# A change to a kernel

A Trainium2 kernel in Tile for eight cores. Each change is traced through the code before it is run; then its result is given, and at the end why.

## The inputs

From the reference program:

~~~python
kernel_name = 'mk_seq_preln_d1_jaxref_r4_24bb2b'
~~~

The reference program's inputs, by name, type and shape, before any split over the cores:

~~~text
L0_attn_x: bfloat16 [2, 2048, 256]
L0_attn_Wq: bfloat16 [256, 256]
L0_attn_Wk: bfloat16 [64, 256]
L0_attn_Wv: bfloat16 [64, 256]
L0_attn_Wg: bfloat16 [64, 256]
L0_attn_Wo: bfloat16 [256, 256]
L0_attn_q_gain: bfloat16 [16]
L0_attn_lambda_param: bfloat16 [16]
L0_ffn_gate_w: bfloat16 [16, 256]
L0_ffn_gate_b: bfloat16 [16]
L0_ffn_We1: bfloat16 [16, 256, 128]
L0_ffn_be1: bfloat16 [16, 128]
L0_ffn_We2: bfloat16 [16, 128, 256]
L0_ffn_be2: bfloat16 [16, 256]
L0_ffn_We3: bfloat16 [16, 256, 128]
L0_ffn_be3: bfloat16 [16, 128]
L0_ffn_ws1: bfloat16 [256, 256]
L0_ffn_bs1: bfloat16 [256]
L0_ffn_ws2: bfloat16 [256, 256]
L0_ffn_bs2: bfloat16 [256]
L0_ffn_ws3: bfloat16 [256, 256]
L0_ffn_bs3: bfloat16 [256]
~~~

## The kernel

This version passes the check below. Parts that the changes do not touch are left out, as marked.

~~~python
import math
import ml_dtypes
import numpy as np
import concourse.bass as bass
from concourse import mybir
from concourse.kernels.custom_comms.mesh import (
    tile_mesh_allgather_device,
    tile_mesh_alltoall_device,
)
F = mybir.dt.float32
B = mybir.dt.bfloat16
AF = mybir.ActivationFunctionType
ALU = mybir.AluOpType
AX = mybir.AxisListType
RG = [list(range(8))]
S = 2048
D = 256
NT = S // 128
# ... lines 19 to 25 left out
        "L0_attn_Wk": (heads, None),
        "L0_attn_Wv": (heads, None),
        "L0_attn_Wg": (heads, None),
        "L0_attn_q_gain": (heads,),
        "L0_attn_lambda_param": (heads,),
    }
def _tables():
    bf = ml_dtypes.bfloat16
    angles = (np.arange(0, 16, 2, dtype=np.float32) / np.float32(16)) * np.float32(math.pi)
    pos = np.arange(S, dtype=np.float32)
    radius = np.float32(1.0) / (np.float32(1.0) + pos[:, None] * np.float32(0.01))
    ang = (pos[:, None] * angles[None, :].astype(np.float32)).astype(np.float32)
    cos = radius * np.cos(ang.astype(np.float64)).astype(np.float32)
    sin = radius * np.sin(ang.astype(np.float64)).astype(np.float32)
    cc = np.concatenate([cos, cos], 1).reshape(NT, 128, 16).transpose(1, 0, 2)
    ss = np.concatenate([sin, -sin], 1).reshape(NT, 128, 16).transpose(1, 0, 2)
    rot = np.stack([cc, ss], 2).astype(np.float32)
    k = np.arange(128)
    ident = np.eye(128, dtype=np.float32)
    cmask = np.where(k[:, None] <= k[None, :], np.float32(3e38), np.float32(0))
    cst = np.concatenate([ident, cmask], 1).astype(bf)
    iblk = np.zeros((64, 4, 256), np.float32)
# ... lines 48 to 59 stand in the diff
    T = {k: nc.inline_tensor(v, name="tbl_" + k) for k, v in _tables().items()}
    x = ins["L0_attn_x"]
    I32 = mybir.dt.int32
    SC = 1.0 / math.sqrt(8.0)
    ISSUE = object()
    def rsqrt(pool, xin, shape, nm):
        y = pool.tile(shape, F, name=nm + "y")
        a = pool.tile(shape, F, name=nm + "a")
        nc.vector.tensor_scalar(a[:].bitcast(I32), xin[:].bitcast(I32), 1, None, op0=ALU.logical_shift_right)
        nc.vector.tensor_scalar(y[:].bitcast(I32), a[:].bitcast(I32), -1.0, float(0x5F3759DF), op0=ALU.mult, op1=ALU.add)
        for _ in range(2):
            nc.vector.tensor_tensor(a[:], y[:], y[:], op=ALU.mult)
            nc.vector.scalar_tensor_tensor(a[:], a[:], -0.5, xin[:], op0=ALU.mult, op1=ALU.mult)
            nc.vector.scalar_tensor_tensor(y[:], a[:], 1.5, y[:], op0=ALU.add, op1=ALU.mult)
        return y
    with (
        tc.sbuf_pool(name="const", bufs=1) as cp,
        tc.sbuf_pool(name="work", bufs=2) as wp,
        tc.sbuf_pool(name="ppool", bufs=12) as pp,
        tc.psum_pool(name="ps_s", bufs=3) as ps_s,
        tc.psum_pool(name="ps_m", bufs=1) as ps_m,
        tc.tile_pool(name="dram", bufs=1, space=bass.MemoryType.DRAM) as dp,
# ... lines 82 to 97 stand in the diff
            turn["i"] += 1
            i = turn["i"] % 2
# ... lines 100 to 113 stand in the diff
        xt = []
        for g in range(4):
            xt.append(cp.tile([128, 4, D], B, name=f"x{g}"))
        nc.sync.dma_start(out=xt[0][:, 0:2, :], in_=x[0, 0:256, :].rearrange("(t p) d -> p t d", p=128))
        nc.sync.dma_start(out=wall[64:80, :], in_=ins["L0_attn_Wk"][:, :])
        nc.sync.dma_start(out=wall[80:96, :], in_=ins["L0_attn_Wv"][:, :])
        nc.scalar.dma_start(out=wall[96:112, :], in_=ins["L0_attn_Wg"][:, :])
        nc.scalar.dma_start(out=cst[:], in_=T["cst"][:, :])
        ident = cst[:, 0:128]
        cmask = cst[:, 128:256]
        rot = cp.tile([128, NT, 2, 16], F, name="rot")
        nc.gpsimd.dma_start(out=rot[:], in_=T["rot"][:, :, :, :])
        nc.sync.dma_start(out=xt[0][:, 2:4, :], in_=x[0, 256:512, :].rearrange("(t p) d -> p t d", p=128))
        gl = cp.tile([128, 24], B, name="gl")
        nc.scalar.dma_start(out=gl[:, 0:4], in_=ins["L0_attn_q_gain"][:].partition_broadcast(128))
        nc.scalar.dma_start(out=gl[:, 4:8], in_=ins["L0_attn_lambda_param"][:].partition_broadcast(128))
        km = cp.tile([128, 2], F, name="km")
        nc.scalar.dma_start(out=km[:], in_=T["km"][:, :])
        warm = cp.tile([1, 2], F, name="warm")
        nc.vector.memset(warm[:], 0.0)
        nc.scalar.activation(warm[:, 1:2], warm[:, 0:1], AF.Exp)
# ... lines 135 to 138 left out
        ystage = []
        for g in range(4):
            t = cp.tile([128, 4, 128], B, name=f"yst{g}")
            nc.sync.dma_start(
                out=t[:, :, 64:128],
                in_=x[0, 512 * g : 512 * g + 512, bass.ds(rof, 64)].rearrange("(t p) d -> p t d", p=128),
            )
            ystage.append(t)
        we1 = cp.tile([128, 18, 2, 128], B, name="we1")
        we3 = cp.tile([128, 18, 2, 128], B, name="we3")
        we2 = cp.tile([128, 18, D], B, name="we2")
        lr1 = cp.tile([128, 18, 128], B, name="lr1")
        lr3 = cp.tile([128, 18, 128], B, name="lr3")
        won = cp.tile([128, 2, D], B, name="won")
        nc.sync.dma_start(out=won[:], in_=ins["L0_attn_Wo"][:, :].rearrange("(c n) k -> n c k", c=2))
        woi = cp.tile([128, 4, D], B, name="woi")
        nc.sync.dma_start(out=woi[64:128, :, :], in_=T["iblk"][:, :, :])
        gwn = cp.tile([16, D], B, name="gwn")
        nc.sync.dma_start(out=gwn[:], in_=ins["L0_ffn_gate_w"][:, :])
        for wt, lr, a, s in ((we1, lr1, "L0_ffn_We1", "L0_ffn_ws1"), (we3, lr3, "L0_ffn_We3", "L0_ffn_ws3")):
            for c in range(2):
                nc.sync.dma_start(out=wt[:, 0:16, c, :], in_=ins[a][:, 128 * c : 128 * c + 128, :].rearrange("e d i -> d e i"))
                nc.sync.dma_start(out=wt[:, 16:18, c, :], in_=ins[s][128 * c : 128 * c + 128, :].rearrange("d (e i) -> d e i", e=2))
            nc.sync.dma_start(out=lr[:, 0:16, :], in_=ins[a][:, 255, :].partition_broadcast(128))
# ... lines 163 to 168 stand in the diff
        nc.sync.dma_start(out=gl[:, 8:24], in_=ins["L0_ffn_gate_b"][:].partition_broadcast(128))
        wsum = cp.tile([112, 1], F, name="wsum")
        nc.vector.tensor_reduce(wsum[:], wall[:], axis=AX.X, op=ALU.add)
        wmean = cp.tile([112, 1], F, name="wmean")
        nc.vector.tensor_scalar(wmean[:], wsum[:], 1.0 / D, None, op0=ALU.mult)
        wc = cp.tile([112, D], B, name="wc")
        nc.vector.tensor_scalar(wc[:], wall[:], wmean[:, 0:1], None, op0=ALU.subtract)
# ... lines 176 to 182 stand in the diff
        nc.vector.tensor_copy(gain5[:, 0:4], gl[:, 0:4])
        lam8 = cp.tile([128, 8], F, name="lam8")
        nc.vector.memset(lam8[:], 1.0)
        nc.vector.tensor_copy(lam8[:, 4:8], gl[:, 4:8])
        QT, KA, KB, V = [], [], [], []
        qtoks, ktoks = [], []
        for g in range(4):
            qtok = cp.tile([128, 4, 128], B, name=f"qtok{g}")
            ktok = cp.tile([128, 4, 128], B, name=f"ktok{g}")
            vt = cp.tile([128, 4, 2, 9], B, name=f"v{g}")
            nc.gpsimd.memset(qtok[:], 0.0)
            nc.gpsimd.memset(ktok[:], 0.0)
            nc.gpsimd.memset(ktok[:].rearrange("p t (h r) -> p t h r", h=4)[:, :, :, 16:18], 1.0)
            nc.gpsimd.memset(vt[:, :, :, 8:9], 1.0)
            qtoks.append(qtok)
            ktoks.append(ktok)
            V.append(vt)
            QT.append(cp.tile([128, 512], B, name=f"QT{g}"))
            KA.append(cp.tile([128, 512], B, name=f"KA{g}"))
            KB.append(cp.tile([128, 512], B, name=f"KB{g}"))
        def prologue(g, t0, nt, first):
            xg = xt[g]
            nm = f"{g}_{t0}"
            xT = wp.tile([128, 2, 4, 128], B, name="xT")
            qk = wp.tile([128, 4, 112], F, name="qk")
# ... lines 208 to 236 stand in the diff
            rt = rot[:, 4 * g + t0 : 4 * g + t0 + nt, :, :]
            cs = rt[:, :, 0, :].unsqueeze(2).broadcast_to([128, nt, 5, 16])
            sn = rt[:, :, 1, :].unsqueeze(2)
            nc.gpsimd.tensor_tensor(qa[:, 0:nt], qv, cs, op=ALU.mult)
            nc.gpsimd.tensor_tensor(qb[:, 0:nt, :, 0:8], qv[:, :, :, 8:16], sn[:, :, :, 0:8].broadcast_to([128, nt, 5, 8]), op=ALU.mult)
            nc.gpsimd.tensor_tensor(qb[:, 0:nt, :, 8:16], qv[:, :, :, 0:8], sn[:, :, :, 8:16].broadcast_to([128, nt, 5, 8]), op=ALU.mult)
            nc.gpsimd.tensor_tensor(qa[:, 0:nt], qa[:, 0:nt], qb[:, 0:nt], op=ALU.add)
            vr = wp.tile([128, nt, 6], F, name=f"vr{nt}")
            ss = wp.tile([128, nt, 5], F, name=f"ss{nt}")
            nc.vector.tensor_scalar(vr[:, :, 5:6], mv[:, 0:nt, 1:2], 1e-5, None, op0=ALU.add)
            nc.vector.tensor_reduce(ss[:], sq[:, 0:nt, :].rearrange("p t (h r) -> p t h r", h=5), axis=AX.X, op=ALU.add)
            nc.vector.scalar_tensor_tensor(vr[:, :, 0:5], vr[:, :, 5:6].broadcast_to([128, nt, 5]), 16 * EPS_F, ss[:], op0=ALU.mult, op1=ALU.add)
# ... lines 249 to 285 stand in the diff
            ss = [ps_s.tile([128, 2, 512], F, name=f"s_{ci}_{j}_{hp}", tag="s") for hp in range(2)]
            for c in range(2):
                K = (KA if c == 0 else KB)[j // 4]
                for h in (2, 3, 0, 1):
                    nc.tensor.matmul(
                        ss[h // 2][:, h % 2, c * w : c * w + w],
                        K[32 * h : 32 * h + 32, kk],
                        QT[g][32 * h : 32 * h + 32, qs],
                        start=True,
# ... lines 295 to 316 stand in the diff
                        qb = (qlo - q0) // 128 + i
                        o = c * w + 128 * i
                        nc.tensor.matmul(
                            pvv[:, qb, c * 4 + h, :],
                            ps[h // 2][:, h % 2, o : o + 128],
                            V[j // 4][:, j % 4, c, :],
                            start=False,
                            stop=True,
                            skip_group_check=True,
                        )
        rcvs = {}
        def finish_chunk(ci, pvv):
            g, t0 = ci // 2, 2 * (ci % 2)
            rec = wp.tile([128, 2, 8, 1], F, name="rec")
            nc.vector.reciprocal(rec[:], pvv[:, :, :, 8:9])
            nc.vector.tensor_tensor(rec[:, :, :, 0], rec[:, :, :, 0], lam8[:].unsqueeze(1).broadcast_to([128, 2, 8]), op=ALU.mult)
            a = wp.tile([128, 2, 8, 8], F, name="a")
            nc.vector.tensor_tensor(a[:], pvv[:, :, :, 0:8], rec[:].broadcast_to([128, 2, 8, 8]), op=ALU.mult)
# ... lines 335 to 343 stand in the diff
                hf = ci % 2
                nc.vector.tensor_copy(snds[g][:, 4 * hf : 4 * hf + 4, :].rearrange("p s t -> p (s t)"), py[:, 0:256])
                if hf == 0:
                    return
                f, sd, hb = g, snds[g], 64
            else:
                sd = cp.tile([128, 8, 32], B, name=f"snd{ci}")
                nc.vector.tensor_copy(sd[:].rearrange("p s t -> p (s t)"), py[:, 0:256])
                f, hb = ci - 3, 32
            rcv = cp.tile([128, 8, hb], B, name=f"rcv{ci}")
            tile_mesh_alltoall_device(tc, rcv[:], sd[:], replica_groups=RG, stream="yx")
# ... lines 355 to 392 stand in the diff
            hb = C // 8
# ... lines 394 to 409 stand in the diff
            nc.vector.bn_stats(st[:], x2[:])
            mv = wp.tile([n, 2], F, name=f"mv2{n}")
            nc.vector.bn_aggr(mv[:], st[:])
            ve = wp.tile([n, 1], F, name=f"ve2{n}")
            nc.vector.tensor_scalar(ve[:], mv[:, 1:2], 1e-5, None, op0=ALU.add)
# ... lines 415 to 531 stand in the diff
                nc.sync.dma_start(
# ... lines 533 to 561 stand in the diff
            if ci not in pvs:
                pv = pvbank[:, 256 * (ci % 2) : 256 * (ci % 2) + 256]
                nc.vector.memset(pv[:, 0:144], 0.0)
# ... lines 565 to 590 stand in the diff
~~~

## The check

Each version is built for the chip and then run in the instruction-level simulator with its race detector on. The run must end, and the outputs must be finite and agree with the reference within bounds. A version can fail by a data race, a semaphore race, a deadlock, NaN or inf, wrong values, a read of memory that it has not written, or a refusal by the build. The simulator fills memory that was never written with NaN and refuses most reads of bytes that still belong to an earlier tile. Tile gives a tile its slot at its first write; tiles of one tag take their slots in the order in which the code first writes them, while other ready work may be reordered; a deadlock over slots is found when the kernel is built.

## Change 1, to the kernel above

~~~diff
--- before.py
+++ after.py
@@ -48,12 +48,15 @@
     for r in range(4):
         for i in range(64):
             iblk[i, r, 64 * r + i] = 1
+    sel = np.zeros((16, 16, 128), np.float32)
+    for e in range(16):
+        sel[e, e, :] = 1
     km = np.zeros((128, 2), np.float32)
     for p in range(128):
         q = p % 32
         km[p, 0] = 1.0 if (q < 8 or q == 16) else 0.0
         km[p, 1] = 1.0 if (8 <= q < 16 or q == 17) else 0.0
-    return dict(rot=np.ascontiguousarray(rot), cst=cst, iblk=iblk.astype(bf), km=km)
+    return dict(sel=sel.astype(bf), rot=np.ascontiguousarray(rot), cst=cst, iblk=iblk.astype(bf), km=km)
 def kernel(tc, ins, outs):
     nc = tc.nc
     out = outs[0]
@@ -82,16 +85,7 @@
     ):
         pvbank = ps_m.tile([128, 512], F, name="pvbank")
         mbank = ps_m.tile([128, 512], F, name="mbank")
-        turn = {"i": 0, "last": None}
-        def chain(inst):
-            if turn["last"] is not None:
-                tc.add_manual_dep(
-                    inst.ins,
-                    turn["last"].name,
-                    mybir.DependencyInfo(mybir.DependencyClass.NoSync, mybir.DependencyReason.DATA),
-                    reason="accumulation groups of one bank stay apart",
-                )
-            turn["last"] = inst.ins
+        turn = {"i": 0}
         def slot(name, s=False):
             if s:
                 return ps_s.tile([128, 1024], F, name=name, tag="s")[:, 0:256]
@@ -100,14 +94,6 @@
             return mbank[:, 256 * i : 256 * i + 256]
         def slotb(name, s=False):
             return slot(name, s).bitcast(B)
-        def mm(in_s, *args, **kw):
-            i = nc.tensor.matmul(*args, **kw)
-            if not in_s:
-                chain(i)
-        def tr(in_s, *args):
-            i = nc.tensor.transpose(*args)
-            if not in_s:
-                chain(i)
         wall = cp.tile([112, D], B, name="wall")
         nc.scalar.dma_start(out=wall[0:64, :], in_=ins["L0_attn_Wq"][:, :])
         cst = cp.tile([128, 256], B, name="cst")
@@ -163,6 +149,8 @@
             nc.sync.dma_start(out=lr[:, 16:18, :], in_=ins[s][255, :].rearrange("(e i) -> e i", e=2).partition_broadcast(128))
         nc.sync.dma_start(out=we2[:, 0:16, :], in_=ins["L0_ffn_We2"][:, :, :].rearrange("e i d -> i e d"))
         nc.sync.dma_start(out=we2[:, 16:18, :], in_=ins["L0_ffn_ws2"][:, :].rearrange("(e i) d -> i e d", e=2))
+        sel = cp.tile([16, 16, 128], B, name="sel")
+        nc.sync.dma_start(out=sel[:], in_=T["sel"][:, :, :])
         be2 = cp.tile([17, D], B, name="be2")
         nc.sync.dma_start(out=be2[0:16, :], in_=ins["L0_ffn_be2"][:, :])
         nc.sync.dma_start(out=be2[16:17, :], in_=ins["L0_ffn_bs2"][:].rearrange("(o d) -> o d", o=1))
@@ -176,7 +164,7 @@
         wT = cp.tile([128, 2, 112], B, name="wT")
         pw = slotb("pw", True)
         for c in range(2):
-            tr(True, pw[:, 128 * c : 128 * c + 112], wc[:, 128 * c : 128 * c + 128], ident[0:112, 0:112])
+            nc.tensor.transpose(pw[:, 128 * c : 128 * c + 112], wc[:, 128 * c : 128 * c + 128], ident[0:112, 0:112])
         nc.vector.tensor_copy(wT[:], pw[:, 0:256].rearrange("p (c o) -> p c o", c=2)[:, :, 0:112])
         gain5 = cp.tile([128, 5], F, name="gain5")
         nc.vector.memset(gain5[:], 1.0)
@@ -208,29 +196,40 @@
             sq = wp.tile([128, 4, 80], F, name="sq")
             st = wp.tile([128, 4, 6], F, name="st")
             mv = wp.tile([128, 4, 2], F, name="mv")
-            for u in range(0, nt, 2):
+            us = range(0, nt, 2)
+            yield len(us), 0
+            pxs = []
+            for u in us:
                 px = slotb(f"px{nm}_{u}", first)
                 for i in range(2):
                     for c in range(2):
                         o = (c * 2 + i) * 128
-                        tr(first, px[:, o : o + 128], xg[:, t0 + u + i, 128 * c : 128 * c + 128], ident)
+                        nc.tensor.transpose(px[:, o : o + 128], xg[:, t0 + u + i, 128 * c : 128 * c + 128], ident)
+                pxs.append(px)
+            yield None
+            for u, px in zip(us, pxs):
                 nc.vector.tensor_copy(xT[:, :, u : u + 2, :], px.rearrange("p (c t n) -> p c t n", c=2, t=2))
-                yield
+            for t in range(nt):
+                nc.vector.bn_stats(st[:, t, :], xg[:, t0 + t, :])
+                nc.vector.bn_aggr(mv[:, t, :], st[:, t, :])
+            yield len(us), 0
+            pqs = []
+            for u in us:
                 pq = slot(f"pq{nm}_{u}", first)
                 pqv = pq[:, 0:224].rearrange("p (t o) -> p t o", t=2)
                 for i in range(2):
                     for c in range(2):
-                        mm(first, pqv[:, i, :], xT[:, c, u + i, :], wT[:, c, :], start=(c == 0), stop=(c == 1))
+                        nc.tensor.matmul(pqv[:, i, :], xT[:, c, u + i, :], wT[:, c, :], start=(c == 0), stop=(c == 1))
+                pqs.append(pqv)
+            yield None
+            for u, pqv in zip(us, pqs):
                 if first:
                     nc.scalar.copy(qk[:, u : u + 2, :], pqv)
                     nc.scalar.activation(sq[:, u : u + 2, :], pqv[:, :, 0:80], AF.Square)
                 else:
                     nc.vector.tensor_copy(qk[:, u : u + 2, :], pqv)
-                    nc.gpsimd.tensor_tensor(sq[:, u : u + 2, :], qk[:, u : u + 2, 0:80], qk[:, u : u + 2, 0:80], op=ALU.mult)
-                for i in range(2):
-                    nc.vector.bn_stats(st[:, u + i, :], xg[:, t0 + u + i, :])
-                    nc.vector.bn_aggr(mv[:, u + i, :], st[:, u + i, :])
-                yield
+            if not first:
+                nc.gpsimd.tensor_tensor(sq[:, 0:nt, :], qk[:, 0:nt, 0:80], qk[:, 0:nt, 0:80], op=ALU.mult)
             qa = wp.tile([128, 4, 5, 16], F, name="qa")
             qb = wp.tile([128, 4, 5, 16], F, name="qb")
             qv = qk[:, 0:nt, 0:80].rearrange("p t (h r) -> p t h r", h=5)
@@ -249,37 +248,41 @@
             rr = rsqrt(wp, vr, [128, nt, 6], f"rr{nt}")
             rg = wp.tile([128, nt, 5], F, name=f"rg{nt}")
             nc.vector.scalar_tensor_tensor(rg[:], rr[:, :, 0:5], 4.0, gain5[:].unsqueeze(1).broadcast_to([128, nt, 5]), op0=ALU.mult, op1=ALU.mult)
-            yield
             qd = qtoks[g][:, t0 : t0 + nt, :].rearrange("p t (h r) -> p t h r", h=4)[:, :, :, 0:16]
             kd = ktoks[g][:, t0 : t0 + nt, :].rearrange("p t (h r) -> p t h r", h=4)[:, :, :, 0:16]
             nc.vector.tensor_tensor(qd, qa[:, 0:nt, 0:4, :], rg[:, :, 0:4].unsqueeze(3).broadcast_to([128, nt, 4, 16]), op=ALU.mult)
             nc.vector.tensor_tensor(
                 kd, qa[:, 0:nt, 4:5, :].broadcast_to([128, nt, 4, 16]), rg[:, :, 4:5].unsqueeze(3).broadcast_to([128, nt, 4, 16]), op=ALU.mult
             )
-            for u in range(0, nt, 2):
+            vg = wp.tile([128, nt, 32], F, name=f"vg{nt}")
+            nc.vector.tensor_tensor(vg[:], qk[:, 0:nt, 80:112], rr[:, :, 5:6].broadcast_to([128, nt, 32]), op=ALU.mult)
+            yield len(us), 0 if first else 2
+            pks = []
+            for u in us:
                 pk = slotb(f"pk{nm}_{u}", first)
                 for i in range(2):
-                    tr(first, pk[:, 128 * i : 128 * i + 128], qtoks[g][:, t0 + u + i, :], ident)
-                    tr(first, pk[:, 256 + 128 * i : 384 + 128 * i], ktoks[g][:, t0 + u + i, :], ident)
+                    nc.tensor.transpose(pk[:, 128 * i : 128 * i + 128], qtoks[g][:, t0 + u + i, :], ident)
+                    nc.tensor.transpose(pk[:, 256 + 128 * i : 384 + 128 * i], ktoks[g][:, t0 + u + i, :], ident)
+                pks.append(pk)
+            yield None
+            for u, pk in zip(us, pks):
                 o = 128 * (t0 + u)
                 nc.vector.tensor_copy(QT[g][:, o : o + 256], pk[:, 0:256])
                 nc.vector.tensor_scalar(KA[g][:, o : o + 256], pk[:, 256:512], km[:, 0:1], None, op0=ALU.mult)
                 nc.vector.tensor_scalar(KB[g][:, o : o + 256], pk[:, 256:512], km[:, 1:2], None, op0=ALU.mult)
-                yield
-            vg = wp.tile([128, nt, 32], F, name=f"vg{nt}")
-            nc.vector.tensor_tensor(vg[:], qk[:, 0:nt, 80:112], rr[:, :, 5:6].broadcast_to([128, nt, 32]), op=ALU.mult)
             eg = wp.tile([128, nt, 16], F, name=f"eg{nt}")
             nc.scalar.activation(eg[:], vg[:, :, 16:32], AF.Tanh, scale=0.5)
             for c in range(2):
                 nc.vector.scalar_tensor_tensor(
                     V[g][:, t0 : t0 + nt, c, 0:8], eg[:, :, 8 * c : 8 * c + 8], 1.0, vg[:, :, 8 * c : 8 * c + 8], op0=ALU.add, op1=ALU.mult
                 )
-            yield
         snds = {}
-        def qk_exp(ci, j):
+        def geom(ci, j):
             q0 = 256 * ci
             qlo = max(q0, 128 * j)
-            w = q0 + 256 - qlo
+            return q0, qlo, q0 + 256 - qlo
+        def qk_mm(ci, j):
+            q0, qlo, w = geom(ci, j)
             g = q0 // 512
             kk = slice((j % 4) * 128, (j % 4) * 128 + 128)
             qs = slice(qlo - 512 * g, qlo - 512 * g + w)
@@ -295,22 +298,20 @@
                         stop=True,
                         tile_position=(32 * h, 0),
                     )
-            ps = []
-            for hp in range(2):
-                p = pp.tile([128, 2, 512], B, name=f"p_{ci}_{j}_{hp}", tag="p")
-                nc.scalar.activation(p[:, :, 0 : 2 * w], ss[hp][:, :, 0 : 2 * w], AF.Exp, scale=SC)
-                if 128 * j >= q0:
-                    pm = p[:, :, 0 : 2 * w].rearrange("p b (c w) -> p b c w", c=2)
-                    for b in range(2):
-                        nc.vector.tensor_tensor(
-                            pm[:, b, :, 0:128], pm[:, b, :, 0:128], cmask.unsqueeze(1).broadcast_to([128, 2, 128]), op=ALU.min
-                        )
-                ps.append(p)
-            return ps
+            return ss
+        def exp_mask(ci, j, hp, ss):
+            q0, qlo, w = geom(ci, j)
+            p = pp.tile([128, 2, 512], B, name=f"p_{ci}_{j}_{hp}", tag="p")
+            nc.scalar.activation(p[:, :, 0 : 2 * w], ss[hp][:, :, 0 : 2 * w], AF.Exp, scale=SC)
+            if 128 * j >= q0:
+                pm = p[:, :, 0 : 2 * w].rearrange("p b (c w) -> p b c w", c=2)
+                for b in range(2):
+                    nc.vector.tensor_tensor(
+                        pm[:, b, :, 0:128], pm[:, b, :, 0:128], cmask.unsqueeze(1).broadcast_to([128, 2, 128]), op=ALU.min
+                    )
+            return p
         def pv_mm(ci, j, ps, pvv):
-            q0 = 256 * ci
-            qlo = max(q0, 128 * j)
-            w = q0 + 256 - qlo
+            q0, qlo, w = geom(ci, j)
             for h in range(4):
                 for c in range(2):
                     for i in range(w // 128):
@@ -335,9 +336,11 @@
             yv = ystage[g][:, t0 : t0 + 2, 0:64].rearrange("p q (h r) -> p q h r", h=4)
             nc.vector.tensor_tensor(yv[:, :, :, 0:8], a[:, :, 0:4, :], a[:, :, 4:8, :], op=ALU.subtract)
             nc.vector.tensor_tensor(yv[:, :, :, 8:16], a[:, :, 0:4, :], a[:, :, 4:8, :], op=ALU.add)
+            yield 1, 1
             py = slotb(f"py{ci}")
             for i in range(2):
-                tr(False, py[:, 128 * i : 128 * i + 128], ystage[g][:, t0 + i, :], ident)
+                nc.tensor.transpose(py[:, 128 * i : 128 * i + 128], ystage[g][:, t0 + i, :], ident)
+            yield None
             if ci < 6:
                 if ci % 2 == 0:
                     snds[g] = cp.tile([128, 8, 64], B, name=f"snd{ci}")
@@ -355,38 +358,43 @@
             rcvs[f] = rcv
         W = {}
         def weights():
+            lg = cp.tile([16, 1], F, name="lg")
+            nc.vector.tensor_copy(lg[:], gwn[:, 255:256])
+            gwc = cp.tile([16, D], B, name="gwc")
+            nc.vector.tensor_scalar(gwc[:], gwn[:], lg[:], None, op0=ALU.subtract)
+            gT = cp.tile([128, 2, 16], B, name="gT")
+            W["gT"] = gT
+            W["gb"] = cp.tile([128, 16], F, name="gb")
+            nc.vector.tensor_copy(W["gb"][:], gl[:, 8:24])
+            for rp in range(2):
+                yield 1, 0
+                po = slotb(f"po{rp}")
+                for r in range(2):
+                    for c in range(2):
+                        o = r * 256 + c * 128
+                        nc.tensor.transpose(po[0:64, o : o + 128], won[:, c, 64 * (2 * rp + r) : 64 * (2 * rp + r) + 64], ident)
+                yield None
+                nc.vector.tensor_scalar(
+                    woi[0:64, 2 * rp : 2 * rp + 2, :], po[0:64, :].rearrange("p (r n) -> p r n", r=2), 0.5, None, op0=ALU.mult
+                )
+            yield 1, 0
+            pb = slotb("pb")
+            for c in range(2):
+                nc.tensor.transpose(pb[:, 64 * c : 64 * c + 16], gwc[:, 128 * c : 128 * c + 128], ident[0:16, 0:16])
+            yield None
+            nc.vector.tensor_copy(gT[:], pb[:, 0:128].rearrange("p (c e) -> p c e", c=2)[:, :, 0:16])
             for wt, lr, bi, bsx in ((we1, lr1, "L0_ffn_be1", "L0_ffn_bs1"), (we3, lr3, "L0_ffn_be3", "L0_ffn_bs3")):
                 for e in range(0, 18, 2):
                     nc.gpsimd.tensor_tensor(
                         wt[:, e : e + 2], wt[:, e : e + 2], lr[:, e : e + 2, :].unsqueeze(2).broadcast_to([128, 2, 2, 128]), op=ALU.subtract
                     )
+                    if e % 4 == 2:
+                        yield 0, 1
+                        yield None
                 nc.sync.dma_start(out=wt[127:128, 0:16, 1, :], in_=ins[bi][:, :].unsqueeze(0))
                 nc.sync.dma_start(out=wt[127:128, 16:18, 1, :], in_=ins[bsx][:].rearrange("(o e i) -> o e i", o=1, e=2))
             nc.gpsimd.tensor_scalar(we2[:, 16:18, :], we2[:, 16:18, :], 0.5, None, op0=ALU.mult)
             nc.gpsimd.tensor_scalar(be2[:], be2[:], 2.0, None, op0=ALU.mult)
-            lg = cp.tile([16, 1], F, name="lg")
-            nc.vector.tensor_copy(lg[:], gwn[:, 255:256])
-            gwc = cp.tile([16, D], B, name="gwc")
-            nc.vector.tensor_scalar(gwc[:], gwn[:], lg[:], None, op0=ALU.subtract)
-            pb = slotb("pb")
-            for c in range(2):
-                tr(False, pb[:, 64 * c : 64 * c + 16], gwc[:, 128 * c : 128 * c + 128], ident[0:16, 0:16])
-            gT = cp.tile([128, 2, 16], B, name="gT")
-            nc.vector.tensor_copy(gT[:], pb[:, 0:128].rearrange("p (c e) -> p c e", c=2)[:, :, 0:16])
-            W["gT"] = gT
-            W["gb"] = cp.tile([128, 16], F, name="gb")
-            nc.vector.tensor_copy(W["gb"][:], gl[:, 8:24])
-            yield
-            for rp in range(2):
-                po = slotb(f"po{rp}")
-                for r in range(2):
-                    for c in range(2):
-                        o = r * 256 + c * 128
-                        tr(False, po[0:64, o : o + 128], won[:, c, 64 * (2 * rp + r) : 64 * (2 * rp + r) + 64], ident)
-                nc.vector.tensor_scalar(
-                    woi[0:64, 2 * rp : 2 * rp + 2, :], po[0:64, :].rearrange("p (r n) -> p r n", r=2), 0.5, None, op0=ALU.mult
-                )
-                yield
         def ffn(f, last):
             rcv = rcvs[f]
             q0, C = (512 * f, 512) if f < 3 else (1536 + 256 * (f - 3), 256)
@@ -394,16 +402,17 @@
             n = 2 * hb
             gT, gb = W["gT"], W["gb"]
             nm = f"{f}"
-            px = slot(f"fx{nm}", last)
+            yield 1, 0
+            px = slot(f"fx{nm}")
             for r in range(4):
-                mm(
-                    last,
+                nc.tensor.matmul(
                     px[0:n, 0:D],
                     rcv[:, 2 * r : 2 * r + 2, :].rearrange("p b t -> p (b t)"),
                     woi[:, r, :],
                     start=(r == 0),
                     stop=(r == 3),
                 )
+            yield None
             x2 = wp.tile([n, D], F, name=f"x2{n}")
             nc.vector.tensor_copy(x2[:], px[0:n, 0:D])
             st = wp.tile([n, 6], F, name=f"st2{n}")
@@ -415,117 +424,158 @@
             rs = rsqrt(wp, ve, [n, 1], f"rs{n}")
             xn = wp.tile([n, D], B, name=f"xn2{n}")
             nc.vector.tensor_scalar(xn[:, 0:255], x2[:, 0:255], mv[:, 0:1], rs[:], op0=ALU.subtract, op1=ALU.mult)
-            nc.gpsimd.memset(xn[:, 255:256], 1.0)
-            yield
-            pt = slotb(f"ft{nm}", last)
+            nc.vector.memset(xn[:, 255:256], 1.0)
+            yield 1, 2
+            pt = slotb(f"ft{nm}")
             for c in range(2):
-                tr(last, pt[:, 128 * c : 128 * c + n], xn[:, 128 * c : 128 * c + 128], ident[0:n, 0:n])
+                nc.tensor.transpose(pt[:, 128 * c : 128 * c + n], xn[:, 128 * c : 128 * c + 128], ident[0:n, 0:n])
+            yield None
             xT = wp.tile([128, 2, n], B, name=f"xT2{n}")
             nc.vector.tensor_copy(xT[:], pt[:, 0:256].rearrange("p (c t) -> p c t", c=2)[:, :, 0:n])
-            pg = slot(f"fg{nm}", last)
+            yield 1, 0
+            pg = slot(f"fg{nm}")
             for c in range(2):
-                mm(last, pg[0:n, 0:16], xT[:, c, :], gT[:, c, :], start=(c == 0), stop=(c == 1))
-            yield
+                nc.tensor.matmul(pg[0:n, 0:16], xT[:, c, :], gT[:, c, :], start=(c == 0), stop=(c == 1))
+            yield None
             mx = wp.tile([n, 1], F, name=f"mx{n}")
             nc.vector.tensor_reduce(mx[:], pg[0:n, 0:16], axis=AX.X, op=ALU.max)
             sh = wp.tile([n, 16], F, name=f"sh{n}")
             nc.vector.tensor_scalar(sh[:], pg[0:n, 0:16], mx[:, 0:1], None, op0=ALU.subtract)
-            ex = wp.tile([n, 16], F, name=f"ex{n}")
-            se = wp.tile([n, 1], F, name=f"se{n}")
-            nc.scalar.activation(ex[:], sh[:], AF.Exp, accum_out=se[:])
-            ri = wp.tile([n, 1], F, name=f"ri{n}")
-            nc.vector.reciprocal(ri[:], se[:])
-            og = wp.tile([n, 16], F, name=f"og{n}")
-            nc.vector.tensor_scalar(og[:], ex[:], ri[:, 0:1], None, op0=ALU.mult)
-            sc = wp.tile([n, 16], F, name=f"sc{n}")
-            nc.vector.tensor_tensor(sc[:], og[:], gb[0:n, :], op=ALU.add)
-            yield
-            sv = sc[:].rearrange("p (g a b) -> p g a b", g=4, a=2)
-            pm = wp.tile([n, 4, 2], F, name=f"pm{n}")
-            nc.vector.tensor_reduce(pm[:], sv, axis=AX.X, op=ALU.max)
-            gs = wp.tile([n, 4, 2], F, name=f"gs{n}")
-            nc.vector.tensor_reduce(gs[:], sv, axis=AX.X, op=ALU.add)
-            cr = wp.tile([n, 4, 1], F, name=f"cr{n}")
-            nc.vector.tensor_tensor(cr[:], pm[:, :, 0:1], pm[:, :, 1:2], op=ALU.add)
-            nc.vector.tensor_tensor(cr[:], cr[:], gs[:, :, 0:1], op=ALU.max)
-            g8 = wp.tile([n, 8], F, name=f"g8{n}")
-            nc.vector.memset(g8[:, 4:8], -1e30)
-            nc.vector.tensor_tensor(g8[:, 0:4].unsqueeze(2), cr[:], gs[:, :, 1:2], op=ALU.max)
-            yield
-            t8 = wp.tile([n, 8], F, name=f"t8{n}")
-            nc.vector.max(t8[:], g8[:])
-            kp = wp.tile([n, 4], F, name=f"kp{n}")
-            nc.vector.tensor_scalar(kp[:], g8[:, 0:4], t8[:, 1:2], -1e30, op0=ALU.is_lt, op1=ALU.mult)
-            sm = wp.tile([n, 16], F, name=f"sm{n}")
-            nc.vector.tensor_tensor(
-                sm[:].rearrange("p (g a) -> p g a", g=4),
-                sc[:].rearrange("p (g a) -> p g a", g=4),
-                kp[:].unsqueeze(2).broadcast_to([n, 4, 4]),
-                op=ALU.add,
-            )
-            s8 = wp.tile([n, 8], F, name=f"s8{n}")
-            nc.vector.max(s8[:], sm[:])
-            cb = wp.tile([n, 17], B, name=f"cb{n}")
-            nc.vector.memset(cb[:, 16:17], 0.5)
-            cf = wp.tile([n, 16], F, name=f"cf{n}")
-            nc.vector.tensor_scalar(cf[:], sm[:], s8[:, 1:2], 0.5, op0=ALU.is_ge, op1=ALU.mult)
-            nc.vector.tensor_tensor(cb[:, 0:16], cf[:], og[:], op=ALU.mult)
-            pc = slotb(f"fc{nm}", last)
-            tr(last, pc[0:17, 0:n], cb[:], ident[0:n, 0:n])
+            hT = wp.tile([128, 18, n], B, name=f"hT{n}")
             cT = wp.tile([17, n], B, name=f"cT{n}")
-            nc.vector.tensor_copy(cT[:], pc[0:17, 0:n])
-            cd = dp.tile([16, n], B, name=f"cd{nm}")
-            nc.sync.dma_start(out=cd[:], in_=cT[0:16, :])
-            cbb = wp.tile([128, 16, n], B, name=f"cbb{n}")
-            nc.sync.dma_start(out=cbb[:], in_=cd[:].partition_broadcast(128))
-            yield
-            hT = wp.tile([128, 18, n], B, name=f"hT{n}")
-            k = (512 if last else 256) // n
-            parts = [(0, 18)] if last else ([(0, 6), (6, 12), (12, 18)] if n == 128 else [(0, 8), (8, 18)])
-            def down(a, b):
-                po = slot(f"fo{nm}_{a}", last)
-                if a == 0:
-                    mm(last, po[0:n, 0:D], cT[:], be2[:], start=True, stop=False)
-                for e in range(a, b):
-                    mm(last, po[0:n, 0:D], hT[:, e, :], we2[:, e, :], start=(e == a and a > 0), stop=(e == b - 1))
-                if b == 18:
-                    ot = cp.tile([n, D], B, name=f"ot{nm}")
-                    nc.vector.tensor_tensor(ot[:], po[0:n, 0:D], x2[:], op=ALU.add)
-                    return ot
-                nc.vector.tensor_tensor(x2[:], po[0:n, 0:D], x2[:], op=ALU.add)
-            for e0 in range(0, 18, k):
-                ne = min(k, 18 - e0)
-                w = ne * n
-                if last:
-                    s = ps_s.tile([128, 2, 512], F, name=f"sf_{e0}", tag="s")
-                    ph = [s[:, 0, 0:w], s[:, 1, 0:w]]
-                else:
-                    ph = [None, None]
+            def gate():
+                ex = wp.tile([n, 16], F, name=f"ex{n}")
+                se = wp.tile([n, 1], F, name=f"se{n}")
+                nc.scalar.activation(ex[:], sh[:], AF.Exp, accum_out=se[:])
+                ri = wp.tile([n, 1], F, name=f"ri{n}")
+                nc.vector.reciprocal(ri[:], se[:])
+                og = wp.tile([n, 16], F, name=f"og{n}")
+                nc.vector.tensor_scalar(og[:], ex[:], ri[:, 0:1], None, op0=ALU.mult)
+                sc = wp.tile([n, 16], F, name=f"sc{n}")
+                nc.vector.scalar_tensor_tensor(sc[:], ex[:], ri[:, 0:1], gb[0:n, :], op0=ALU.mult, op1=ALU.add)
+                sv = sc[:].rearrange("p (g a b) -> p g a b", g=4, a=2)
+                pm = wp.tile([n, 4, 2], F, name=f"pm{n}")
+                nc.vector.tensor_reduce(pm[:], sv, axis=AX.X, op=ALU.max)
+                gs = wp.tile([n, 4, 2], F, name=f"gs{n}")
+                nc.vector.tensor_reduce(gs[:], sv, axis=AX.X, op=ALU.add)
+                cr = wp.tile([n, 4, 1], F, name=f"cr{n}")
+                nc.vector.tensor_tensor(cr[:], pm[:, :, 0:1], pm[:, :, 1:2], op=ALU.add)
+                nc.vector.tensor_tensor(cr[:], cr[:], gs[:, :, 0:1], op=ALU.max)
+                g8 = wp.tile([n, 8], F, name=f"g8{n}")
+                nc.vector.memset(g8[:, 4:8], -1e30)
+                nc.vector.tensor_tensor(g8[:, 0:4].unsqueeze(2), cr[:], gs[:, :, 1:2], op=ALU.max)
+                t8 = wp.tile([n, 8], F, name=f"t8{n}")
+                nc.vector.max(t8[:], g8[:])
+                kp = wp.tile([n, 4], F, name=f"kp{n}")
+                nc.vector.tensor_scalar(kp[:], g8[:, 0:4], t8[:, 1:2], -1e30, op0=ALU.is_lt, op1=ALU.mult)
+                sm = wp.tile([n, 16], F, name=f"sm{n}")
+                nc.vector.tensor_tensor(
+                    sm[:].rearrange("p (g a) -> p g a", g=4),
+                    sc[:].rearrange("p (g a) -> p g a", g=4),
+                    kp[:].unsqueeze(2).broadcast_to([n, 4, 4]),
+                    op=ALU.add,
+                )
+                s8 = wp.tile([n, 8], F, name=f"s8{n}")
+                nc.vector.max(s8[:], sm[:])
+                cb = wp.tile([n, 17], B, name=f"cb{n}")
+                nc.vector.memset(cb[:, 16:17], 0.5)
+                cf = wp.tile([n, 16], F, name=f"cf{n}")
+                nc.vector.tensor_scalar(cf[:], sm[:], s8[:, 1:2], 0.5, op0=ALU.is_ge, op1=ALU.mult)
+                nc.vector.tensor_tensor(cb[:, 0:16], cf[:], og[:], op=ALU.mult)
+                return cb
+            def up(e0, ne, ph):
                 for a, wt in enumerate((we1, we3)):
-                    if not last:
-                        ph[a] = slot(f"h{a}_{nm}_{e0}")[:, 0:w]
                     for e in range(ne):
                         for c in range(2):
-                            mm(last, ph[a][:, e * n : e * n + n], wt[:, e0 + e, c, :], xT[:, c, :], start=(c == 0), stop=(c == 1))
-                    if a == 0:
-                        he = wp.tile([128, 512], F, name="he")
-                        nc.scalar.activation(he[:, 0:w], ph[0], AF.Tanh, scale=0.5)
-                        hu = wp.tile([128, 512], B, name="hu")
-                        nc.vector.scalar_tensor_tensor(hu[:, 0:w], he[:, 0:w], 1.0, ph[0], op0=ALU.add, op1=ALU.mult)
-                        yield
-                dst = hT[:, e0 : e0 + ne, :].rearrange("p e t -> p (e t)")
-                if e0 >= 16:
-                    nc.vector.tensor_tensor(dst, hu[:, 0:w], ph[1], op=ALU.mult)
-                else:
-                    hv = wp.tile([128, 512], B, name="hv")
-                    nc.vector.tensor_tensor(hv[:, 0:w], hu[:, 0:w], ph[1], op=ALU.mult)
-                    eng = nc.vector if last else nc.gpsimd
-                    eng.tensor_tensor(dst, hv[:, 0:w], cbb[:, e0 : e0 + ne, :].rearrange("p e t -> p (e t)"), op=ALU.mult)
-                yield
-                if parts and e0 >= parts[0][1] and parts[0][1] < 18:
-                    down(*parts.pop(0))
-                    yield
-            ot = down(*parts.pop(0))
+                            nc.tensor.matmul(ph[a][:, e * n : e * n + n], wt[:, e0 + e, c, :], xT[:, c, :], start=(c == 0), stop=(c == 1))
+            def post(e0, ne, ph):
+                w = ne * n
+                he = wp.tile([128, 512], F, name="he")
+                nc.scalar.activation(he[:, 0:w], ph[0], AF.Tanh, scale=0.5)
+                hu = wp.tile([128, 512], B, name="hu")
+                nc.vector.scalar_tensor_tensor(hu[:, 0:w], he[:, 0:w], 1.0, ph[0], op0=ALU.add, op1=ALU.mult)
+                nc.vector.tensor_tensor(hT[:, e0 : e0 + ne, :].rearrange("p e t -> p (e t)"), hu[:, 0:w], ph[1], op=ALU.mult)
+            def down(po, a, b):
+                if a == 0:
+                    nc.tensor.matmul(po[0:n, 0:D], cT[:], be2[:], start=True, stop=False)
+                for e in range(a, b):
+                    nc.tensor.matmul(po[0:n, 0:D], hT[:, e, :], we2[:, e, :], start=(e == a and a > 0), stop=(e == b - 1))
+            if last:
+                cb = gate()
+                big = [ps_s.tile([128, 2, 512], F, name=f"sf_{e0}", tag="s") for e0 in range(2)]
+                batches = [(0, 8, [big[0][:, a, :] for a in range(2)]), (8, 8, [big[1][:, a, :] for a in range(2)])]
+                sl = slot("f4s")
+                batches.append((16, 2, [sl[:, 0 : 2 * n], sl[:, 2 * n : 4 * n]]))
+                for bt in batches:
+                    up(*bt)
+                    post(*bt)
+                yield 1, 0
+                pc = slotb(f"fc{nm}")
+                nc.tensor.transpose(pc[0:17, 0:n], cb[:], ident[0:n, 0:n])
+                nc.vector.tensor_copy(cT[:], pc[0:17, 0:n])
+                cbig = ps_s.tile([128, 16, n], F, name="cbig", tag="s")
+                for e in range(16):
+                    nc.tensor.matmul(cbig[:, e, :], sel[:, e, :], cT[0:16, :], start=True, stop=True)
+                for e in (0, 8):
+                    nc.vector.tensor_tensor(hT[:, e : e + 8, :], hT[:, e : e + 8, :], cbig[:, e : e + 8, :], op=ALU.mult)
+                po = slot(f"fo{nm}")
+                down(po, 0, 18)
+                yield None
+            else:
+                k = 256 // n
+                todo = list(range(0, 18, k))
+                parts = [(0, 6), (6, 12), (12, 18)] if n == 128 else [(0, 8), (8, 18)]
+                cbb = wp.tile([128, 16, n], B, name=f"cbb{n}")
+                done = 0
+                step = 0
+                def comb(hi):
+                    for e in range(done, hi, k):
+                        h = hT[:, e : e + k, :].rearrange("p e t -> p (e t)")
+                        nc.gpsimd.tensor_tensor(h, h, cbb[:, e : e + k, :].rearrange("p e t -> p (e t)"), op=ALU.mult)
+                pc = cb = None
+                while todo or parts:
+                    step += 1
+                    if parts and step > 9 and done >= parts[0][1]:
+                        yield 1, 0
+                        a, b = parts.pop(0)
+                        po = slot(f"fo{nm}_{a}")
+                        down(po, a, b)
+                        yield None
+                        if b == 18:
+                            break
+                        nc.vector.tensor_tensor(x2[:], po[0:n, 0:D], x2[:], op=ALU.add)
+                        continue
+                    if step == 5:
+                        yield 1, 0
+                        pc = slotb(f"fc{nm}")
+                        nc.tensor.transpose(pc[0:17, 0:n], cb[:], ident[0:n, 0:n])
+                        yield None
+                        nc.vector.tensor_copy(cT[:], pc[0:17, 0:n])
+                        cd = dp.tile([16, n], B, name=f"cd{nm}")
+                        nc.sync.dma_start(out=cd[:], in_=cT[0:16, :])
+                        nc.sync.dma_start(out=cbb[:], in_=cd[:].partition_broadcast(128))
+                        continue
+                    if not todo:
+                        yield 0, 1
+                        yield None
+                        if step >= 7:
+                            comb(16)
+                            done = 18
+                        continue
+                    yield 2, 0
+                    e0 = todo.pop(0)
+                    ne = min(k, 18 - e0)
+                    ph = [slot(f"h{a}_{nm}_{e0}")[:, 0 : ne * n] for a in range(2)]
+                    up(e0, ne, ph)
+                    yield None
+                    post(e0, ne, ph)
+                    if step == 1:
+                        cb = gate()
+                    if step >= 7:
+                        comb(min(16, e0 + ne))
+                        done = e0 + ne
+            ot = cp.tile([n, D], B, name=f"ot{nm}")
+            nc.vector.tensor_tensor(ot[:], po[0:n, 0:D], x2[:], op=ALU.add)
             al = cp.tile([n, 8, D], B, name=f"al{nm}")
             tile_mesh_allgather_device(tc, al[:], ot[:], "R p f -> S p R f", replica_groups=RG, stream="out")
             for b in range(2):
@@ -533,29 +583,7 @@
                     out=out[b, q0 : q0 + C, :].rearrange("(r t) d -> t r d", r=8),
                     in_=al[hb * b : hb * b + hb, :, :],
                 )
-            yield
-        def drain(*gens):
-            gens = list(gens)
-            while gens:
-                for gnr in list(gens):
-                    if next(gnr, ISSUE) is ISSUE:
-                        gens.remove(gnr)
-        drain(prologue(0, 0, 2, True), prologue(0, 2, 2, True))
         units = [(ci, j) for ci in range(8) for j in range(2 * ci + 2)]
-        plan = [
-            (0, 5, lambda: prologue(1, 0, 4, False), 8),
-            (6, 12, weights, 3),
-            (7, 18, lambda: prologue(2, 0, 4, False), 8),
-            (11, 26, lambda: ffn(0, False), 30),
-            (27, 40, lambda: prologue(3, 0, 4, False), 8),
-            (26, 42, lambda: ffn(1, False), 30),
-            (46, 57, lambda: ffn(2, False), 30),
-            (60, 72, lambda: ffn(3, False), 22),
-        ]
-        state = []
-        for a, b, fac, n in plan:
-            state.append([a, b, fac, n, 0, None])
-        pend = None
         pvs = {}
         def do_pv(u):
             ci, j, ps = u
@@ -565,26 +593,75 @@
                 pvs[ci] = pv[:, 0:144].rearrange("p (q h v) -> p q h v", q=2, h=8)
             pv_mm(ci, j, ps, pvs[ci])
             if j == 2 * ci + 1:
-                finish_chunk(ci, pvs[ci])
-        for ui, (ci, j) in enumerate(units):
-            ps = qk_exp(ci, j)
-            if pend is not None:
-                do_pv(pend)
-            pend = (ci, j, ps)
-            for s in state:
-                a, b, fac, n, done, gnr = s
-                if ui < a or done is None:
-                    continue
-                if gnr is None:
-                    gnr = s[5] = fac()
-                want = math.ceil(n * (ui - a + 1) / (b - a + 1))
-                while s[4] is not None and (s[4] < want or ui >= b):
-                    if next(gnr, ISSUE) is ISSUE:
-                        s[4] = None
-                    else:
-                        s[4] += 1
-        do_pv(pend)
-        for s in state:
-            if s[4] is not None:
-                drain(s[5] if s[5] is not None else s[2]())
-        drain(ffn(4, True))
+                return finish_chunk(ci, pvs[ci])
+        class Filler:
+            def __init__(self, gen, rank=2):
+                self.gen, self.open, self.dead, self.rank = gen, False, False, rank
+                self.go()
+            def go(self):
+                v = next(self.gen, ISSUE)
+                if v is ISSUE:
+                    self.dead, self.open = True, False
+                elif v is None:
+                    self.open = True
+                else:
+                    self.open = False
+                    self.need, self.wait = v
+        active = []
+        def close_parts():
+            for f in active:
+                if f.open:
+                    f.go()
+            active[:] = [f for f in active if not f.dead]
+        def open_parts():
+            budget = 2
+            for f in sorted(active, key=lambda f: f.rank):
+                if f.wait > 0:
+                    f.wait -= 1
+                elif f.need <= budget:
+                    budget -= f.need
+                    f.go()
+            active[:] = [f for f in active if not f.dead]
+        def run_all():
+            while active:
+                close_parts()
+                open_parts()
+        plan = {
+            4: [(weights, 1)],
+            9: [(lambda: prologue(2, 0, 4, False), 1)],
+            18: [(lambda: ffn(0, False), 2)],
+            30: [(lambda: prologue(3, 0, 4, False), 1)],
+            36: [(lambda: ffn(1, False), 2)],
+            46: [(lambda: ffn(2, False), 2)],
+            59: [(lambda: ffn(3, False), 2)],
+        }
+        with tc.manual_schedule(engines={mybir.EngineType.PE, mybir.EngineType.Activation}):
+            active += [Filler(prologue(0, 0, 2, True)), Filler(prologue(0, 2, 2, True))]
+            run_all()
+            active.append(Filler(prologue(1, 0, 4, False), 1))
+            open_parts()
+            close_parts()
+            open_parts()
+            close_parts()
+            pend = None
+            s_next = qk_mm(*units[0])
+            for ui, (ci, j) in enumerate(units):
+                cur = s_next
+                p0 = exp_mask(ci, j, 0, cur)
+                close_parts()
+                if ui + 1 < len(units):
+                    s_next = qk_mm(*units[ui + 1])
+                if pend is not None:
+                    fin = do_pv(pend)
+                    if fin is not None:
+                        active.append(Filler(fin, 0))
+                for fac, rank in plan.get(ui, []):
+                    active.append(Filler(fac(), rank))
+                open_parts()
+                p1 = exp_mask(ci, j, 1, cur)
+                pend = (ci, j, [p0, p1])
+            run_all()
+            active.append(Filler(do_pv(pend)))
+            run_all()
+            active.append(Filler(ffn(4, True)))
+            run_all()
~~~

### Trace

1. The diff, hunk by hunk.
 - `_tables`: new `sel` [16,16,128], bf16.
 - Setup: `chain`, `mm`, `tr` and their manual dependencies go; `mbank` halves (one bank) are still given alternately by `slot`.
 - New const tile `sel`, loaded on `nc.sync`; `pw` uses a plain transpose.
 - `prologue`: yields `(need, wait)` or None; opening parts write PSUM, closing parts read it; `sq` and bn_stats move.
 - `qk_exp` splits into `qk_mm` (two tag "s" tiles) and `exp_mask`.
 - `finish_chunk` becomes a generator.
 - `weights` is reordered and cut into pieces.
 - `ffn`: `gate`, `up`, `post`, `down`, `comb`; the last one takes `cbig` on tag "s".
 - Driver: `Filler`, budget 2 per round, under `tc.manual_schedule` for PE and Activation.

2. PSUM space. Tag "s" has 3 slots of 1024 fp32 = 4 KiB = 2 banks, so 6 banks; `pvbank` and `mbank` make 8. `cbig` is 16*64*4 = 4096 bytes per partition, the same size. `sel` adds 4096 bytes per SBUF partition while `hv` gives back 2048; the growth is small.

3. Do three "s" slots suffice when `qk_mm` runs a unit ahead? In unit 0, h order (2,3,0,1) first writes `ss[1]` (#1), then `ss[0]` (#2). `exp_mask(ci, j, 0, cur)` reads #2 before `qk_mm(*units[ui + 1])`. The next `ss[1]` takes the third slot (#3), and its `ss[0]` (#4) takes the slot of #2, whose last reader stands earlier. `p1` then frees #1 for unit 2's `ss[1]`. Even a wait for #1 would not close a cycle, since `p1` needs only matmuls already issued. Middle and last units repeat this; at ui=71 there is no next `qk_mm`. The early `px`, `pq` and `pk` tiles come two at a time and are read by the closing parts before the next pair.

4. Can two accumulation groups cross in `mbank`, now that `chain` is gone? The Trainium skill's PSUM page says a `first_mm` matmul clears written bits over the whole bank of the quadrants it writes. A group whose sum is half done would lose it. Here every group (px, pq, pg, up, down) is emitted from its start to its stop with no yield between, and `engines={mybir.EngineType.PE, ...}` keeps PE in code order. The same page has matmuls complete in program order. Groups do not interleave. `pvbank` is another bank, seeded by `nc.vector.memset(pv[:, 0:144], 0.0)` with no start.

5. Can a half be given again before its reader is emitted? A round opens at most two halves, because `f.need <= budget` starts from 2, and `close_parts()` emits all readers before the next `open_parts()`. Alternation makes the two halves distinct. In the last ffn, `f4s` is read by `post` before `pc` (other half) and `po` (f4s's half). `mbank` is one tile, so Tile orders engines over its bank.

6. Does `ffn(0)` read expert weights before `weights` has centred them? Tile would order the accesses as emitted, so early emission would mean wrong values. Weights: opens po0 at ui=4, po1 at 5, pb at 6; ui=7 closes and does we1 e=0,2. Each `yield 0, 1` then costs two units: 9 (4,6), 11 (8,10), 13 (12,14), 15 (we1 16, bias DMAs, we3 0,2), 17, 19, 21 (we3 12,14), and 23 (we3 16, DMAs, `we2`, `be2`). `ffn(0)`: px at 18; pt has wait 2, counted down at 19 and 20, and opens at 21 beside the ci=3 finisher (1+1 = budget); pg at 22. At 23 its closing part reaches step 1, and `up` is emitted in `open_parts` at 23. `close_parts` ran all of the rest of weights earlier in that same unit. The margin is one half round, but the order holds.

7. Are other products emitted in time? `prologue(1)` ends at ui=3, and QT[1] is first read by `qk_mm` at ui=5. `prologue(2)` opens at 9 and 10, waits at 11 and 12, is blocked at 13 by a finisher, opens at 14, closes at 15; needed at 19. `prologue(3)` opens at 30, is blocked at 31, opens at 32 and 35, closes at 36; needed at 41. Receives: rcvs[0] at 8, [1] at 22, [2] at 44, [3] at 58, against ffn starts 18, 36, 46, 59. rcvs[4] follows the last `run_all`.

8. The ffn step machine, n=128, k=2. Steps 1-4 do e0=0..6; `cb = gate()` at 1; step 5 makes cT and cbb; 6 does e0=8; 7 does e0=10 and `comb(12)` from 0; 8 and 9 reach done=16; 10 and 11 are down (0,6) and (6,12); 12 does e0=16 with an empty comb and done=18; 13 is down (12,18) and breaks. For n=64, k=4: 1-4 do e0=0..12, 5 makes cbb, 6 does e0=16; step 7 combs 0..15; 8 and 9 idle; 10 and 11 go down and break. Every routed expert is scaled once, and the shared pair not at all, as `we2[:, 16:18]` carries its 0.5.

9. The last ffn: `sel[:, e, :]` [16,128] against `cT[0:16, :]` [16,64] gives row e on all 128 partitions, which is the broadcast wanted. Eight closed groups fill each bank. The multiply has one PSUM input, `cbig`, on VectorE, and that is legal. Batches use 8*64 = 512 columns, one bank per half; sf_0, sf_1 and cbig take the three slots.

10. Two-slot work tags: could ffn(2) need a slot held by ffn(0)? ffn(0) goes down at 36, 37, (up at 38), 39 and ends at 40; ffn(2) starts at 46 with only ffn(1) alive. ffn(1)'s final down opens at 54 and ffn(2)'s step 1 at 55. n=64 names are separate and serve ffn(3) and ffn(4) only. No tile waits on a later one.

11. Operands and moved reads: `comb` and the new `sq` run on GpSimd over SBUF only (hT, cbb, qk). `mv` is filled for all t before `vr` reads it; `vg` uses `rr` and `qk`, already written. `finish_chunk` reads `pvv` during `Filler` construction, ahead of the memset for ci+2 in that half. `run_all` ends, since every need is at most 2.

12. Weighing: no fault followed from any step. The riskiest new access is `up` of ffn(0) reading `we1`/`we3`, closed by `close_parts()` preceding `open_parts()` at ui=23. What remains open is how `tc.manual_schedule` treats helpers such as the mesh collectives, which the printed lines do not show. The forecast is a pass.

Verdict before the run: it passes the check (chance of passing: 82 in 100).

### Result

The version passed the check.

## Why change 1 passed

A near version read memory that it had not written, or went out of bounds:

~~~text
concourse.bass_interp.WorkerFailure: Worker process crashed during simulation: 1 (exit code 1), 2 (exit code 1), 3 (exit code 1), 4 (exit code 1), 5 (exit code 1), 6 (exit code 1), 7 (exit code 1), 8 (exit code 1)
Worker 1 raised RuntimeError: Attempt to read data for sbuf tensor QT3_234 (id: 57) accessed memory that's uninitialized
(The other workers' errors are in this exception's `raised`, and on stderr.)
~~~

From that version to this one:

~~~diff
--- before.py
+++ after.py
@@ -596,6 +596,6 @@
                 return finish_chunk(ci, pvs[ci])
         class Filler:
-            def __init__(self, gen):
-                self.gen, self.open, self.dead = gen, False, False
+            def __init__(self, gen, rank=2):
+                self.gen, self.open, self.dead, self.rank = gen, False, False, rank
                 self.go()
             def go(self):
@@ -616,5 +616,5 @@
         def open_parts():
             budget = 2
-            for f in active:
+            for f in sorted(active, key=lambda f: f.rank):
                 if f.wait > 0:
                     f.wait -= 1
@@ -628,16 +628,16 @@
                 open_parts()
         plan = {
-            4: [weights],
-            9: [lambda: prologue(2, 0, 4, False)],
-            18: [lambda: ffn(0, False)],
-            30: [lambda: prologue(3, 0, 4, False)],
-            36: [lambda: ffn(1, False)],
-            46: [lambda: ffn(2, False)],
-            59: [lambda: ffn(3, False)],
+            4: [(weights, 1)],
+            9: [(lambda: prologue(2, 0, 4, False), 1)],
+            18: [(lambda: ffn(0, False), 2)],
+            30: [(lambda: prologue(3, 0, 4, False), 1)],
+            36: [(lambda: ffn(1, False), 2)],
+            46: [(lambda: ffn(2, False), 2)],
+            59: [(lambda: ffn(3, False), 2)],
         }
         with tc.manual_schedule(engines={mybir.EngineType.PE, mybir.EngineType.Activation}):
             active += [Filler(prologue(0, 0, 2, True)), Filler(prologue(0, 2, 2, True))]
             run_all()
-            active.append(Filler(prologue(1, 0, 4, False)))
+            active.append(Filler(prologue(1, 0, 4, False), 1))
             open_parts()
             close_parts()
@@ -655,7 +655,7 @@
                     fin = do_pv(pend)
                     if fin is not None:
-                        active.insert(0, Filler(fin))
-                for fac in plan.get(ui, []):
-                    active.append(Filler(fac()))
+                        active.append(Filler(fin, 0))
+                for fac, rank in plan.get(ui, []):
+                    active.append(Filler(fac(), rank))
                 open_parts()
                 p1 = exp_mask(ci, j, 1, cur)
~~~

The change orders the emission itself, so a consumer must be emitted after its producer. The place where the near version breaks this is `prologue(3)`. `units` gives ci=6 its first unit at index 42, and `qk_mm(*units[ui + 1])` emits it at ui=41, reading `QT[3]`. The writer is the closing part after `pk`.

In this version `for f in sorted(active, key=lambda f: f.rank):` serves the prologue (rank 1) before `ffn(0)` (rank 2). It opens at 30, loses 31 to the ci=4 finisher, opens at 32 and 35 and writes `QT[3]` at 36, before 41.

The near version walked `active` in list order, so `ffn(0)`, added at 18, stood ahead. By count (intermediate rounds not run), `ffn(0)` takes 30 and 32 to 36, and the finisher takes its share at 31. Each leaves fewer than the two halves the prologue needs. The prologue opens at 37 and 38, waits at 39 and 40, opens `pk` at 41 and would write `QT[3]` at 42. The read at 41 precedes it, which fits `QT3_234` "accessed memory that's uninitialized".

The deciding rule, that a read must be emitted after the write it needs, comes from the code's order and the message.

On a chip. No chip run of this version is shown, and a pass in the simulator leaves that open.

The trace in hindsight. Right forecast. Step 7 decided it: `prologue(3)` "opens at 32 and 35, closes at 36; needed at 41" recounts exactly, though it never says that `sorted(active, key=lambda f: f.rank)` makes it so. One clause of step 7 is false: `rcvs[4]` does not follow the last `run_all`. It is set in the second of the three `run_all()` calls after the loop, before `Filler(ffn(4, True))` reads it, so the order still holds. Step 12 names `up` of `ffn(0)` at ui=23 as the riskiest access; the near run shows `QT[3]` was the one a reordering breaks. The recounts in steps 6, 8 and 10 (23, thirteen steps, 54 and 55) hold. Step 12's open doubt about `tc.manual_schedule` and the mesh helpers, whose lines are not printed, is settled for the simulator only.

To carry over. When a change hands a shared PSUM budget to generators in rounds, count for each producer the round in which its write is emitted, with its rivals' claims, against the round of the first read.
